# A change to a kernel

A Trainium2 kernel in raw Bass. Each change is traced through the code before it is run; then its result is given, and at the end why.

## The inputs

From the reference program:

~~~python
kernel_name = 'mk_xattn_seq_d4_seqx_r8_68c3e7'
~~~

The reference program's inputs, by name, type and shape:

~~~text
x: float32 [32, 64, 256]
ctx_2048: float32 [32, 64, 256]
mask_1x1xSxS2_fc1: float32 [1, 1, 64, 64]
mask_Bx1xSxS2_ff1: float32 [32, 1, 64, 64]
mask_BxS2_ik0: int32 [32, 64]
L0_xattn_ln1_s: float32 [256]
L0_xattn_ln1_b: float32 [256]
L0_xattn_w_qkv: float32 [256, 768]
L0_xattn_b_qkv: float32 [768]
L0_xattn_w_ao: float32 [256, 256]
L0_xattn_b_ao: float32 [256]
L0_xattn_ln2_s: float32 [256]
L0_xattn_ln2_b: float32 [256]
L0_xattn_w_q: float32 [256, 256]
L0_xattn_b_q: float32 [256]
L0_xattn_w_kv: float32 [256, 512]
L0_xattn_b_kv: float32 [512]
L0_xattn_w_co: float32 [256, 256]
L0_xattn_b_co: float32 [256]
L0_xattn_ln3_s: float32 [256]
L0_xattn_ln3_b: float32 [256]
L0_xattn_w1: float32 [256, 1024]
L0_xattn_b1: float32 [1024]
L0_xattn_w2: float32 [1024, 256]
L0_xattn_b2: float32 [256]
L1_xattn_q_w: float32 [256, 256]
L1_xattn_q_b: float32 [256]
L1_xattn_kv_w: float32 [256, 512]
L1_xattn_kv_b: float32 [512]
L1_xattn_out_w: float32 [256, 256]
L1_xattn_out_b: float32 [256]
L1_xattn_postnorm_w: float32 [256]
L1_xattn_mlp_w1: float32 [256, 1024]
L1_xattn_mlp_b1: float32 [1024]
L1_xattn_mlp_w2: float32 [1024, 256]
L1_xattn_mlp_b2: float32 [256]
L2_xattn_ln1_scale: float32 [256]
L2_xattn_ln1_offset: float32 [256]
L2_xattn_wq1: float32 [256, 2048]
L2_xattn_bq1: float32 [2048]
L2_xattn_wk1: float32 [256, 2048]
L2_xattn_bk1: float32 [2048]
L2_xattn_wv1: float32 [256, 2048]
L2_xattn_bv1: float32 [2048]
L2_xattn_wo1: float32 [2048, 256]
L2_xattn_bo1: float32 [256]
L2_xattn_bias_k1: float32 [1, 1, 16, 128]
L2_xattn_bias_v1: float32 [1, 1, 16, 128]
L2_xattn_ln2_scale: float32 [256]
L2_xattn_ln2_offset: float32 [256]
L2_xattn_wq2: float32 [256, 2048]
L2_xattn_bq2: float32 [2048]
L2_xattn_wk2: float32 [256, 2048]
L2_xattn_bk2: float32 [2048]
L2_xattn_wv2: float32 [256, 2048]
L2_xattn_bv2: float32 [2048]
L2_xattn_wo2: float32 [2048, 256]
L2_xattn_bo2: float32 [256]
L2_xattn_bias_k2: float32 [1, 1, 16, 128]
L2_xattn_bias_v2: float32 [1, 1, 16, 128]
L2_xattn_ln_mlp_scale: float32 [256]
L2_xattn_ln_mlp_offset: float32 [256]
L2_xattn_w_fc1: float32 [256, 1024]
L2_xattn_b_fc1: float32 [1024]
L2_xattn_w_fc2: float32 [1024, 256]
L2_xattn_b_fc2: float32 [256]
L3_xattn_ln1_w: float32 [256]
L3_xattn_ln1_b: float32 [256]
L3_xattn_ln2_w: float32 [256]
L3_xattn_ln2_b: float32 [256]
L3_xattn_maa_x: float32 [256]
L3_xattn_maa_w1: float32 [256, 160]
L3_xattn_maa_w2: float32 [5, 32, 256]
L3_xattn_maa_stack: float32 [5, 256]
L3_xattn_time_decay: float32 [256]
L3_xattn_decay_w1: float32 [256, 64]
L3_xattn_decay_w2: float32 [64, 256]
L3_xattn_faaaa: float32 [32, 8]
L3_xattn_Wr: float32 [256, 256]
L3_xattn_Wk: float32 [256, 256]
L3_xattn_Wv: float32 [256, 256]
L3_xattn_Wg: float32 [256, 256]
L3_xattn_Wo: float32 [256, 256]
L3_xattn_gn_w: float32 [256]
L3_xattn_gn_b: float32 [256]
L3_xattn_ffn_maa_k: float32 [256]
L3_xattn_ffn_maa_r: float32 [256]
L3_xattn_ffn_Wk: float32 [256, 256]
L3_xattn_ffn_Wr: float32 [256, 256]
L3_xattn_ffn_Wv: float32 [256, 256]
~~~

## The kernel

This version passes the check below. Parts that the changes do not touch are left out, as marked.

~~~python
import numpy as np
from contextlib import ExitStack
import concourse.bass as bass
from concourse import mybir
F32 = mybir.dt.float32
I32 = mybir.dt.int32
ALU = mybir.AluOpType
ACT = mybir.ActivationFunctionType
AX = mybir.AxisListType
BATCH, SEQ, DIM = 32, 64, 256
P = 128
PER_TILE = P // SEQ
TILES = BATCH // PER_TILE
ROUNDS = TILES // 2
DC = DIM // P
HIDDEN = 4 * DIM
HC = HIDDEN // P
HEADS, HEAD = 16, 16
PAIRS = HEADS // 2
MASKED = 10000.0
MINUS_INF = -1.0e30
# ... lines 22 to 24 left out
        self.sem, self.engine, self.per_round, self.n = sem, engine, per_round, 0
        self.loop_pass = None
    def begin(self, n=0):
        self.n = n
    def mark(self, instruction):
        self.n += 1
        return instruction.then_inc(self.sem, 1)
    def wait(self, i):
        through = i if self.loop_pass is None else self.loop_pass
        self.engine.wait_ge(self.sem, through * self.per_round + self.n)
    def check(self, ahead=0):
        n = self.n - ahead
        assert n == self.per_round, f"links per round: {n}, stated {self.per_round}"
def count(i, per_round, k):
    return i * per_round + k + 1
# ... lines 40 to 57 left out
        links.loop_pass = 0
# ... lines 59 to 104 left out
WIDE = 128
L2_VECTOR_LINKS = HEADS * 4
# ... lines 107 to 144 left out
        def sb(name, shape, dtype=F32):
            return held.enter_context(nc.sbuf_tensor("l0_" + name, shape, dtype))
# ... lines 147 to 159 left out
        pad = [sb(f"pad{s}", [P, 1]) for s in range(2)]
        minus_half = sb("minus_half", [P, 1])
        xn = [sb(f"xn{s}", [P, DIM]) for s in range(2)]
        hT = [sb(f"hT{s}", [P, DC, P]) for s in range(2)]
        cT = [sb(f"cT{s}", [P, DC, P]) for s in range(2)]
        qT = [sb(f"qT{s}", [P, DC, P]) for s in range(2)]
        kT = [sb(f"kT{s}", [P, DC, 2, P]) for s in range(2)]
        vp = [sb(f"vp{s}", [P, PER_TILE, PAIRS, 2, HEAD + 1]) for s in range(2)]
        probs = [sb(f"probs{s}", [P, 4, 2 * DC, SEQ]) for s in range(2)]
        row_max = [sb(f"row_max{s}", [P, HEADS]) for s in range(2)]
        pT = [sb(f"pT{s}", [P, PAIRS, P]) for s in range(2)]
        inv_sum = [sb(f"inv_sum{s}", [P, HEADS]) for s in range(2)]
# ... lines 172 to 177 left out
        ps_s = held.enter_context(nc.psum_tensor("l0_ps_s", [P, 4, BANK], F32))
        ps_a = [held.enter_context(nc.psum_tensor(f"l0_ps_a{s}", [P, BANK], F32)) for s in range(2)]
        ps_b = [held.enter_context(nc.psum_tensor(f"l0_ps_b{s}", [P, BANK], F32)) for s in range(2)]
        x_loaded = [sem(f"x_loaded{s}") for s in range(2)]
# ... lines 182 to 185 left out
        set_up = sem("set_up")
        scores_read = sem("scores_read")
        vector_set_up = sem("vector_set_up")
        vector_step = sem("vector_step")
# ... lines 190 to 193 left out
        hT_ready = [sem(f"hT_ready{s}") for s in range(2)]
        cT_in_psum = [sem(f"cT_in_psum{s}") for s in range(2)]
        cT_ready = [sem(f"cT_ready{s}") for s in range(2)]
        k_in_psum = [sem(f"k_in_psum{s}") for s in range(2)]
        v_in_psum = [sem(f"v_in_psum{s}") for s in range(2)]
        q_in_psum = [sem(f"q_in_psum{s}") for s in range(2)]
        q_ready = [sem(f"q_ready{s}") for s in range(2)]
        k_ready = [sem(f"k_ready{s}") for s in range(2)]
        v_ready = [sem(f"v_ready{s}") for s in range(2)]
        s_in_psum = [sem(f"s_in_psum{s}") for s in range(2)]
        s_masked = [sem(f"s_masked{s}") for s in range(2)]
        shifted = [sem(f"shifted{s}") for s in range(2)]
        p_ready = [sem(f"p_ready{s}") for s in range(2)]
        pT_in_psum = [sem(f"pT_in_psum{s}") for s in range(2)]
        pT_lo_ready = [sem(f"pT_lo_ready{s}") for s in range(2)]
        pT_hi_ready = [sem(f"pT_hi_ready{s}") for s in range(2)]
        o_in_psum = [sem(f"o_in_psum{s}") for s in range(2)]
# ... lines 211 to 219 left out
        wq = [w["l0_w_qkv"][:, :, 0:DIM], w["l0_w_q"][:, :, :]]
        wk = [w["l0_w_qkv"][:, :, DIM:2 * DIM], w["l0_w_kv"][:, :, 0:DIM]]
        wv = [w["l0_w_qkv"][:, :, 2 * DIM:3 * DIM], w["l0_w_kv"][:, :, DIM:2 * DIM]]
        wo = [w["l0_w_ao"], w["l0_w_co"]]
        w1, w2 = w["l0_w1"], w["l0_w2"]
        scale = HEAD ** -0.5
# ... lines 226 to 278 left out
            def residual(n):
                return lambda i, s: residual_with_bias(n, s, x_tile[s] if n == 0 else res[s], ("l0_b_ao", "l0_b_co", "l0_b2")[n])
# ... lines 281 to 291 left out
            def queries(i, a, s):
                act.wait_ge(q_in_psum[s], count(i, 2, a))
                for c in range(DC):
                    last = nc.scalar.activation(qT[s][:, c, :], ps_b[s][:, c * P:(c + 1) * P], ACT.Identity,
                                                bias=col(f"l0_bq{a}", c), scale=1.0)
                last.then_inc(q_ready[s], 1)
# ... lines 298 to 305 left out
            def exponentials(i, a, s):
                for half in range(2):
                    groups = probs[s][:, 2 * half:2 * half + 2]
                    act.wait_ge(shifted[s], count(i, 4, 2 * a + half))
                    nc.scalar.activation(groups, groups, ACT.Exp).then_inc(p_ready[s], 1)
            def probs_transposed(i, a, s):
                act.wait_ge(pT_in_psum[s], count(i, 4, 2 * a))
                nc.scalar.activation(pT[s][:, 0:PAIRS // 2, :], ps_a[s][:].rearrange("k (h q) -> k h q", q=P),
                                     ACT.Copy).then_inc(pT_lo_ready[s], 1)
# ... lines 315 to 381 left out
                def maxima(scores, tops):
                    links.mark(nc.vector.tensor_reduce(tops, scores, AX.X, ALU.max))
# ... lines 384 to 395 left out
            def probs_transposed(i, a, s):
                dve.wait_ge(pT_in_psum[s], count(i, 4, 2 * a + 1))
                nc.vector.tensor_copy(pT[s][:, PAIRS // 2:, :], ps_b[s][:].rearrange("k (h q) -> k h q", q=P)
                                      ).then_inc(pT_hi_ready[s], 1)
# ... lines 400 to 440 left out
            def context(i, s):
                pe.wait_ge(c_loaded[s], count(i, 1, 0) * 16)
                for c in range(DC):
                    last = nc.tensor.transpose(ps_b[s][:, c * P:(c + 1) * P], c_tile[s][:, c * P:(c + 1) * P], ident)
                last.then_inc(cT_in_psum[s], 1)
# ... lines 446 to 544 left out
def resampler_layer(nc, x_in, ctx, key_mask, x_out, w, col, row, ident, parity):
    with ExitStack() as held:
        semaphores, running = [], ExitStack()
        def sb(name, shape, dtype=F32):
            return held.enter_context(nc.sbuf_tensor("l1_" + name, shape, dtype))
# ... lines 550 to 555 left out
        bias = [sb(f"bias{s}", [P, 2 * SEQ]) for s in range(2)]
# ... lines 557 to 560 left out
        pad = [sb(f"pad{s}", [P, 1]) for s in range(2)]
# ... lines 562 to 564 left out
        hT = [sb(f"hT{s}", [P, DC, P]) for s in range(2)]
        srcT = [sb(f"srcT{s}", [P, DC, PER_TILE, 2, SEQ]) for s in range(2)]
        qT = [sb(f"qT{s}", [P, DC, P]) for s in range(2)]
        kT = [sb(f"kT{s}", [P, DC, 2, 2 * P]) for s in range(2)]
        v = [sb(f"v{s}", [P, PER_TILE, HEADS, HEAD + 1]) for s in range(2)]
        probs = [sb(f"probs{s}", [P, 4, 2 * DC, 2 * SEQ]) for s in range(2)]
        row_max = [sb(f"row_max{s}", [P, HEADS]) for s in range(2)]
        pT = [sb(f"pT{s}", [P, HEADS, P]) for s in range(2)]
        inv_sum = [sb(f"inv_sum{s}", [P, HEADS]) for s in range(2)]
# ... lines 574 to 580 left out
        ps_s = held.enter_context(nc.psum_tensor("l1_ps_s", [P, 4, BANK], F32))
        ps_a = [held.enter_context(nc.psum_tensor(f"l1_ps_a{s}", [P, BANK], F32)) for s in range(2)]
        ps_b = [held.enter_context(nc.psum_tensor(f"l1_ps_b{s}", [P, BANK], F32)) for s in range(2)]
        x_loaded = [sem(f"x_loaded{s}") for s in range(2)]
# ... lines 585 to 587 left out
        set_up = sem("set_up")
        scores_read = sem("scores_read")
        vector_step = sem("vector_step")
# ... lines 591 to 594 left out
        hT_ready = [sem(f"hT_ready{s}") for s in range(2)]
# ... lines 596 to 598 left out
        cT_ready = [sem(f"cT_ready{s}") for s in range(2)]
        k_in_psum = [sem(f"k_in_psum{s}") for s in range(2)]
        q_in_psum = [sem(f"q_in_psum{s}") for s in range(2)]
        v_in_psum = [sem(f"v_in_psum{s}") for s in range(2)]
        q_ready = [sem(f"q_ready{s}") for s in range(2)]
        k_ready = [sem(f"k_ready{s}") for s in range(2)]
        v_ready = [sem(f"v_ready{s}") for s in range(2)]
        s_in_psum = [sem(f"s_in_psum{s}") for s in range(2)]
# ... lines 607 to 609 left out
        p_ready = [sem(f"p_ready{s}") for s in range(2)]
        pT_in_psum = [sem(f"pT_in_psum{s}") for s in range(2)]
        pT_lo_ready = [sem(f"pT_lo_ready{s}") for s in range(2)]
        pT_hi_ready = [sem(f"pT_hi_ready{s}") for s in range(2)]
        o_in_psum = [sem(f"o_in_psum{s}") for s in range(2)]
# ... lines 615 to 624 left out
        wq, wk, wv, wo = w["l1_q_w"], w["l1_k_w"], w["l1_v_w"], w["l1_out_w"]
        w1, w2 = w["l1_mlp_w1"], w["l1_mlp_w2"]
        scale = 1.0 / HEAD
# ... lines 628 to 691 left out
            def queries(i, s):
                act.wait_ge(q_in_psum[s], count(i, 1, 0))
                for c in range(DC):
                    last = nc.scalar.activation(qT[s][:, c, :], ps_b[s][:, c * P:(c + 1) * P], ACT.Identity,
                                                bias=col("l1_bq", c), scale=1.0)
                last.then_inc(q_ready[s], 1)
            def values(i, s):
                act.wait_ge(v_in_psum[s], count(i, 1, 0))
                nc.scalar.activation(v[s][:, :, :, 0:HEAD].rearrange("k b h d -> k (b h) d"),
                                     ps_b[s][:].rearrange("k (m d) -> k m d", d=HEAD), ACT.Copy).then_inc(v_ready[s], 1)
            def exponentials(i, s):
                for half in range(2):
                    groups = probs[s][:, 2 * half:2 * half + 2]
                    act.wait_ge(shifted[s], count(i, 2, half))
                    nc.scalar.activation(groups, groups, ACT.Exp).then_inc(p_ready[s], 1)
            def probs_transposed(i, s):
                for half in range(2):
                    act.wait_ge(pT_in_psum[s], count(i, 4, 2 * half))
                    nc.scalar.activation(pT[s][:, 8 * half:8 * half + 4, :], ps_a[s][:].rearrange("k (h q) -> k h q", q=P),
                                         ACT.Copy).then_inc(pT_lo_ready[s], 1)
# ... lines 712 to 778 left out
            def probs_transposed(i, s):
                for half in range(2):
                    dve.wait_ge(pT_in_psum[s], count(i, 4, 2 * half + 1))
                    nc.vector.tensor_copy(pT[s][:, 8 * half + 4:8 * half + 8, :], ps_b[s][:].rearrange("k (h q) -> k h q", q=P)
                                          ).then_inc(pT_hi_ready[s], 1)
# ... lines 784 to 807 left out
        def _(pe):
# ... lines 809 to 819 left out
            def context(i, s):
                pe.wait_ge(c_loaded[s], count(i, 1, 0) * 16)
                for c in range(DC):
                    last = nc.tensor.transpose(ps_b[s][:, c * P:(c + 1) * P], c_tile[s][:, c * P:(c + 1) * P], ident)
                last.then_inc(cT_in_psum[s], 1)
# ... lines 825 to 886 left out
            def project_out(i, s):
                pe.wait_ge(aT_ready[s], count(i, 1, 0))
                for k in range(DC):
                    last = nc.tensor.matmul(ps_a[s][:, 0:DIM], aT[s][:, k, :], wo[:, k, :],
                                            start=(k == 0), stop=(k == DC - 1))
                last.then_inc(y_in_psum[s], 1)
# ... lines 893 to 915 left out
class Normed:
    def __init__(self, nc, sb, sem, x_tile, ps_x, scale_of, bias_of, ident):
        self.nc, self.x_tile, self.ps_x, self.scale_of, self.bias_of, self.ident = nc, x_tile, ps_x, scale_of, bias_of, ident
        self.stats = [sb(f"stats{u}", [P, 6]) for u in range(2)]
        self.pad = [sb(f"pad{u}", [P, 1]) for u in range(2)]
# ... lines 921 to 925 left out
        self.hT = sb("hT", [P, DC, 2 * P])
        self.x_loaded = sem("x_loaded")
# ... lines 928 to 931 left out
        self.xT_in_psum = sem("xT_in_psum")
        self.hT_ready = sem("hT_ready")
    def variances(self, dve, r):
        nc = self.nc
        dve.wait_ge(self.x_loaded, count(r, 1, 0) * 16)
        for u in range(2):
            nc.vector.bn_stats(self.stats[u][:], self.x_tile[:, u, :]).then_inc(self.norm_step, 1)
        for u in range(2):
            dve.wait_ge(self.norm_step, count(r, 4, u))
            nc.vector.memset(self.pad[u][:], 0.0)
            nc.vector.bn_aggr(self.mean_var[u][:], self.stats[u][:]).then_inc(self.norm_step, 1)
        for u in range(2):
            dve.wait_ge(self.norm_step, count(r, 4, 2 + u))
            nc.vector.tensor_scalar(self.var_eps[u][:], self.mean_var[u][:, 1:2], LN_EPS, None, ALU.add
                                    ).then_inc(self.var_ready, 1)
    def inverse_deviations(self, pool, r):
        for u in range(2):
            pool.wait_ge(self.var_ready, count(r, 2, u))
            self.nc.gpsimd.tensor_tensor(self.rstd[u][:], self.var_eps[u][:], self.minus_half[:], ALU.pow
                                         ).then_inc(self.rstd_ready, 1)
    def normalised(self, dve, r):
        for u in range(2):
            dve.wait_ge(self.rstd_ready, count(r, 2, u))
            self.nc.vector.tensor_scalar(self.xn[:, u, :], self.x_tile[:, u, :], self.mean_var[u][:, 0:1], self.rstd[u][:],
                                         ALU.subtract, ALU.mult).then_inc(self.xn_ready, 1)
    def transposed(self, pe, r):
        for u in range(2):
            pe.wait_ge(self.xn_ready, count(r, 2, u))
            for c in range(DC):
                last = self.nc.tensor.transpose(self.ps_x[:, (c * 2 + u) * P:(c * 2 + u + 1) * P],
                                                self.xn[:, u, c * P:(c + 1) * P], self.ident)
        last.then_inc(self.xT_in_psum, 1)
    def scaled(self, act, r):
        act.wait_ge(self.xT_in_psum, count(r, 1, 0))
        for c in range(DC):
            last = self.nc.scalar.activation(self.hT[:, c, :], self.ps_x[:, c * 2 * P:(c + 1) * 2 * P], ACT.Identity,
                                             bias=self.bias_of(c), scale=self.scale_of(c))
        last.then_inc(self.hT_ready, 1)
def wide_attention(nc, a, x_in, ctx, x_out, w, col, row, ident, prefetch=None):
    with ExitStack() as held:
        semaphores, running = [], ExitStack()
        def sb(name, shape, dtype=F32):
            return held.enter_context(nc.sbuf_tensor(f"l2a{a}_" + name, shape, dtype))
        def sem(name):
            semaphores.append(held.enter_context(nc.semaphore(f"l2a{a}_" + name)))
            return semaphores[-1]
# ... lines 978 to 984 stand in the diff
        x_tile = sb("x_tile", [P, 2, DIM])
# ... lines 986 to 1009 stand in the diff
        x_loaded, c_loaded, stored = norm.x_loaded, sem("c_loaded"), sem("stored")
        set_up = sem("set_up")
        gap_ready = sem("gap_ready")
        folded_in_psum = sem("folded_in_psum")
        folded_ready = sem("folded_ready")
        vector_step = sem("vector_step")
        cT_in_psum = sem("cT_in_psum")
        cT_ready = sem("cT_ready")
        q_in_psum, q_ready = sem("q_in_psum"), sem("q_ready")
        k_in_psum, k_ready = sem("k_in_psum"), sem("k_ready")
        learned_key_ready = sem("learned_key_ready")
        v_in_psum, v_ready = sem("v_in_psum"), sem("v_ready")
        s_in_psum = sem("s_in_psum")
        shift_ready = sem("shift_ready")
        exp_ready = sem("exp_ready")
        p_ready = sem("p_ready")
        learned_ready = sem("learned_ready")
        pT_in_psum, pT_ready = sem("pT_in_psum"), sem("pT_ready")
        o_in_psum, o_ready = sem("o_in_psum"), sem("o_ready")
        learnedT_in_psum, learnedT_ready = sem("learnedT_in_psum"), sem("learnedT_ready")
        y_in_psum = sem("y_in_psum")
        y_ready = sem("y_ready")
        sums_read = sem("sums_read")
# ... lines 1033 to 1048 stand in the diff
            sp.dma_start(c_tile[:], rows_of(ctx, 0)).then_inc(c_loaded, 16)
            sp.dma_start(x_tile[:], rows_of(x_in, 0)).then_inc(x_loaded, 16)
            sp.sem_inc(stored, 16)
            if prefetch:
                prefetch(sp)
            with sp.Fori(0, ROUNDS - 1) as i:
                sp.wait_ge(cT_in_psum, count(i, 1, 0))
                sp.nop()
                sp.dma_start(c_tile[:], rows_of(ctx, i * ROUND + ROUND)).then_inc(c_loaded, 16)
                sp.wait_ge(res_b_ready, count(i, 2, 1))
                sp.wait_ge(norm.xn_ready, count(i, 2, 1))
                sp.nop()
                sp.dma_start(x_tile[:], rows_of(x_in, i * ROUND + ROUND)).then_inc(x_loaded, 16)
                sp.wait_ge(y_ready, count(i, 2, 1))
                sp.nop()
                sp.dma_start(rows_of(x_out, i * ROUND), y_out[:]).then_inc(stored, 16)
            sp.wait_ge(y_ready, 2 * ROUNDS)
            sp.dma_start(rows_of(x_out, (ROUNDS - 1) * ROUND), y_out[:]).then_inc(stored, 16)
            sp.wait_ge(stored, 16 * (ROUNDS + 1))
        @block.gpsimd
        def _(pool):
# ... lines 1070 to 1180 stand in the diff
                dve.wait_ge(stored, (i + 1) * 16)
                for u in range(2):
                    last = nc.vector.tensor_tensor(y_out[:, u, :], ps_y[:, u * DIM:(u + 1) * DIM], res_b[:, u, :], ALU.add)
# ... lines 1184 to 1208 stand in the diff
            nc.vector.tensor_tensor(gap_columns[:, 0:(HEADS - 1) * (ONES + 2) + 1:ONES + 2], bias_v, bv, ALU.subtract
                                    ).then_inc(gap_ready, 1)
            nc.vector.tensor_copy(gap_columns[:, ONES:HEADS * (ONES + 1):ONES + 1], bv).then_inc(gap_ready, 1)
# ... lines 1212 to 1223 stand in the diff
                pe.wait_ge(c_loaded, count(r, 1, 0) * 16)
                for c in range(DC):
                    for u in range(2):
# ... lines 1227 to 1325 stand in the diff
    with ExitStack() as held:
        semaphores, running = [], ExitStack()
        def sb(name, shape, dtype=F32):
            return held.enter_context(nc.sbuf_tensor("l2m_" + name, shape, dtype))
# ... lines 1330 to 1332 left out
        ROUND = 2 * P
        x_tile = sb("x_tile", [P, 2, DIM])
        res_b = sb("res_b", [P, 2, DIM])
        hidT = sb("hidT", [P, HC, ROUND])
        y_out = sb("y_out", [P, 2, DIM])
        ps_hid = [held.enter_context(nc.psum_tensor(f"l2m_ps_hid{j}", [P, BANK], F32)) for j in range(4)]
        ps_y, ps_x = (held.enter_context(nc.psum_tensor("l2m_ps_" + n, [P, BANK], F32)) for n in "yx")
        norm = Normed(nc, sb, sem, x_tile, ps_x, lambda c: col("l2_ln2_s", c), lambda c: col("l2_ln2_b", c), ident)
        x_loaded, stored = norm.x_loaded, sem("stored")
        set_up = sem("set_up")
# ... lines 1343 to 1346 left out
        sums_read = sem("sums_read")
        def rows_of(dram, first):
            return dram[bass.ds(first, ROUND), :].rearrange("(u p) d -> p u d", p=P)
        def rounds(engine, body):
            with engine.Fori(0, ROUNDS - 1) as i:
                body(i, True)
            body(ROUNDS - 1, False)
        block = running.enter_context(nc.Block())
        @block.sync
        def _(sp):
            sp.dma_start(x_tile[:], rows_of(x_in, 0)).then_inc(x_loaded, 16)
# ... lines 1358 to 1360 left out
            with sp.Fori(0, ROUNDS - 1) as i:
                sp.wait_ge(res_b_ready, count(i, 2, 1))
                sp.wait_ge(norm.xn_ready, count(i, 2, 1))
                sp.nop()
                sp.dma_start(x_tile[:], rows_of(x_in, i * ROUND + ROUND)).then_inc(x_loaded, 16)
                sp.wait_ge(y_ready, count(i, 2, 1))
                sp.nop()
                sp.dma_start(rows_of(x_out, i * ROUND), y_out[:]).then_inc(stored, 16)
            sp.wait_ge(y_ready, 2 * ROUNDS)
            sp.dma_start(rows_of(x_out, (ROUNDS - 1) * ROUND), y_out[:]).then_inc(stored, 16)
            sp.wait_ge(stored, 16 * (ROUNDS + 1))
        @block.gpsimd
        def _(pool):
            nc.gpsimd.memset(norm.minus_half[:], -0.5).then_inc(set_up, 1)
            pool.wait_ge(set_up, 1)
            norm.inverse_deviations(pool, 0)
            def body(i, more):
                pool.wait_ge(sums_read, count(i, 1, 0))
# ... lines 1379 to 1384 left out
        def _(act):
            def body(i, more):
                for j in range(4):
                    act.wait_ge(hid_in_psum, count(i, 4, j))
                    for c in range(2):
                        last = nc.scalar.activation(hidT[:, 2 * j + c, :], ps_hid[j][:, c * ROUND:(c + 1) * ROUND], ACT.Gelu,
                                                    bias=col("l2_b_fc1", 2 * j + c), scale=1.0)
# ... lines 1392 to 1397 left out
        def _(dve):
            def add_residual(i):
# ... lines 1400 to 1407 left out
            def body(i, more):
# ... lines 1409 to 1443 left out
def recurrent_layer(nc, x_in, ctx, x_out, w, col, ident, select, head_of):
    with ExitStack() as held:
        semaphores, running = [], ExitStack()
        def sb(name, shape, dtype=F32):
            return [held.enter_context(nc.sbuf_tensor(f"l3_{name}{s}", shape, dtype)) for s in range(2)]
# ... lines 1449 to 1453 left out
        NB = PER_TILE
# ... lines 1455 to 1460 left out
        pad = sb("pad", [P, 1])
# ... lines 1462 to 1475 left out
        kT, vT, rT, gT = (sb(n, [P, DC, P]) for n in ("kT", "vT", "rT", "gT"))
# ... lines 1477 to 1491 left out
        x_loaded, rows_loaded, state_loaded, stored = (both(n) for n in ("x_loaded", "rows_loaded", "state_loaded", "stored"))
        set_up = sem("set_up")
        vector_step = sem("vector_step")
# ... lines 1495 to 1497 left out
        xT_in_psum, xnT_ready = both("xT_in_psum"), both("xnT_ready")
# ... lines 1499 to 1503 left out
        k_in_psum, k_ready = both("k_in_psum"), both("k_ready")
        v_in_psum, v_ready = both("v_in_psum"), both("v_ready")
# ... lines 1506 to 1527 left out
        one = lambda i: count(i, 1, 0)
# ... lines 1529 to 1885 left out
            def attended(i, s):
                pe.wait_ge(att_ready[s], one(i))
                transposed(banks[s][2], att[s]).then_inc(attT_in_psum[s], 1)
            def project_out(i, s):
                pe.wait_ge(gated_ready[s], one(i))
                tokens_out(banks[s][3], w["l3_Wo"], gated[s]).then_inc(y_in_psum[s], 1)
# ... lines 1892 to 1909 left out
def program(nc, dram, x_out, layers=(0, 1, 2, 3)):
    with ExitStack() as held:
        def sb(name, shape):
            return held.enter_context(nc.sbuf_tensor(name, shape, F32))
        cols = sb("cols", [P, NCOLS])
        rows = sb("rows", [P, NROWS * DIM])
        ident = sb("ident", [P, P])
# ... lines 1917 to 1920 left out
        col = lambda name, c, n=1: cols[:, COL_AT[name] + c:COL_AT[name] + c + n]
# ... lines 1922 to 2016 left out
    for weights in LAYER_WEIGHTS:
# ... lines 2018 to 2035 left out
~~~

## The check

Each version is built for the chip and then run in the instruction-level simulator with its race detector on. The run must end, and the outputs must be finite and agree with the reference within bounds. A version can fail by a data race, a semaphore race, a deadlock, NaN or inf, wrong values, a read of memory that it has not written, or a refusal by the build. The simulator fills memory that was never written with NaN and refuses most reads of bytes that still belong to an earlier tile.

## Change 1, to the kernel above

~~~diff
--- before.py
+++ after.py
@@ -978,7 +978,9 @@
         def bank(name):
             return held.enter_context(nc.psum_tensor(f"l2a{a}_ps_" + name, [P, BANK], F32))
         ROUND = 2 * P
-        KEYS = P + 1
+        NU, NB = 2, PER_TILE
+        PAIR = HEADS // 2
+        KEYS = SEQ + 1
         ONES = 2 * HEADS
         scale = WIDE ** -0.5
         wq, wk, wv, wo = (w[f"l2_{n}{a + 1}"] for n in ("wq", "wk", "wv", "wo"))
@@ -986,24 +988,23 @@
         c_tile = sb("c_tile", [P, 2, DIM])
         one = sb("one", [P, 1])
         cT = sb("cT", [P, DC, ROUND])
-        qT = sb("qT", [P, ROUND])
-        kT = sb("kT", [P, 2, KEYS])
-        v = [[sb(f"v{g}{u}", [P, 4 * WIDE]) for u in range(2)] for g in range(2)]
-        other_sequence = sb("other_sequence", [P, KEYS])
-        probs = [sb(f"probs{u}", [P, KEYS]) for u in range(2)]
-        pad = [sb(f"carrier{u}", [P, 1]) for u in range(2)]
-        row_max = [sb(f"row_max{u}", [P, 1]) for u in range(2)]
-        shift = [sb(f"shift{u}", [P, 1]) for u in range(2)]
-        row_sum = [sb(f"row_sum{u}", [P, 1]) for u in range(2)]
-        inv_sum = [sb(f"inv_sum{u}", [P, 1]) for u in range(2)]
-        learned = [sb(f"learned{u}", [P, P]) for u in range(2)]
-        learnedT = sb("learnedT", [P, 2, P])
-        pT = sb("pT", [P, 2, P])
-        oT = sb("oT", [P, 2, P])
+        qT = sb("qT", [P, 2, ROUND])
+        kT = sb("kT", [P, 2, NB * NU, KEYS])
+        v = [[sb(f"v{g}{b}", [P, 4 * WIDE]) for b in range(NB)] for g in range(2)]
+        exps = sb("exps", [P, 2 * NU, KEYS])
+        probs = sb("probs", [P, 2 * NU, SEQ])
+        row_max = sb("row_max", [P, 2 * NU])
+        shift = sb("shift", [P, 2 * NU])
+        row_sum = sb("row_sum", [P, 2 * NU])
+        inv_sum = sb("inv_sum", [P, 2 * NU])
+        learned = sb("learned", [P, NU, P])
+        learnedT = sb("learnedT", [P, NU, P])
+        pT = sb("pT", [P, 2 * NB, NU, SEQ])
+        oT = sb("oT", [P, 2, NU, NB, SEQ])
         res_b = sb("res_b", [P, 2, DIM])
         y_out = sb("y_out", [P, 2, DIM])
         value_gap = sb("value_gap", [P, HEADS, ONES + 1])
-        gap_out = sb("gap_out", [ONES + 1, DIM])
+        gap_out = sb("gap_out", [P, DIM])
         ps_q, ps_k, ps_v, ps_s, ps_p, ps_o, ps_y, ps_x = (bank(n) for n in "qkvspoyx")
         norm = Normed(nc, sb, sem, x_tile, ps_x, lambda c: col(f"l2_ln{a}_s", c), lambda c: col(f"l2_ln{a}_b", c), ident)
         hT = norm.hT
@@ -1033,16 +1034,29 @@
         res_b_ready = sem("res_b_ready")
         def rows_of(dram, first):
             return dram[bass.ds(first, ROUND), :].rearrange("(u p) d -> p u d", p=P)
-        def per_head(i, h):
-            return count(i, HEADS, h)
-        def per_head_tile(i, h, u):
-            return count(i, 2 * HEADS, h * 2 + u)
-        def value_event(i, g, u):
-            return count(i, 8, g * 2 + u)
-        def rounds(engine, body):
+        def per_pair(i, p):
+            return count(i, PAIR, p)
+        def value_event(i, g, b):
+            return count(i, 2 * 4, g * 2 + b)
+        def slots(engine, slot, end):
+            def body(i, more):
+                def pair(p):
+                    if p < PAIR:
+                        return i, p
+                    return (i + 1, p - PAIR) if more else None
+                for j in range(PAIR):
+                    slot(i, j, pair(j + 2), pair(j + 1), (i, j), more)
+                end(i, more)
+            slot(0, -2, (0, 0), None, None, True)
+            slot(0, -1, (0, 1), (0, 0), None, True)
             with engine.Fori(0, ROUNDS - 1) as i:
                 body(i, True)
             body(ROUNDS - 1, False)
+        def value_block(i, j, more):
+            g, b = divmod(j + 3, 2)
+            if g < 4:
+                return i, g, b
+            return (i + 1, g - 4, b) if more else None
         block = running.enter_context(nc.Block())
         @block.sync
         def _(sp):
@@ -1070,111 +1084,119 @@
             nc.gpsimd.memset(norm.minus_half[:], -0.5).then_inc(set_up, 1)
             nc.gpsimd.memset(one[:], 1.0).then_inc(set_up, 1)
             nc.gpsimd.memset(value_gap[:], 0.0).then_inc(set_up, 1)
-            nc.gpsimd.memset(other_sequence[:], 0.0).then_inc(set_up, 1)
-            for u in range(2):
-                nc.gpsimd.memset(learned[u][:], 0.0).then_inc(set_up, 1)
+            nc.gpsimd.memset(gap_out[:], 0.0).then_inc(set_up, 1)
+            nc.gpsimd.memset(learned[:], 0.0).then_inc(set_up, 1)
+            nc.gpsimd.memset(pT[:], 0.0).then_inc(set_up, 1)
             pool.wait_ge(set_up, 6)
-            for b in range(2):
-                nc.gpsimd.memset(other_sequence[b * SEQ:(b + 1) * SEQ, (1 - b) * SEQ:(2 - b) * SEQ], MINUS_INF).then_inc(set_up, 1)
-            pool.wait_ge(set_up, 8)
-            for u in range(2):
-                nc.gpsimd.memset(learned[u][:, ONES:ONES + 1], 1.0).then_inc(set_up, 1)
-            pool.wait_ge(set_up, 10)
+            nc.gpsimd.memset(learned[:, :, ONES:ONES + 1], 1.0).then_inc(set_up, 1)
+            pool.wait_ge(set_up, 7)
             norm.inverse_deviations(pool, 0)
-            def learned_key(i, h):
-                pool.wait_ge(k_in_psum, per_head(i, h))
-                nc.gpsimd.tensor_tensor(kT[:, :, P:KEYS], col(f"l2_bias_k{a + 1}", h).unsqueeze(1).to_broadcast([P, 2, 1]),
-                                        one[:].unsqueeze(1).to_broadcast([P, 2, 1]), ALU.mult).then_inc(learned_key_ready, 1)
-            def learned_probability(i, h):
-                for u in range(2):
-                    pool.wait_ge(p_ready, per_head_tile(i, h, u))
-                    if h == 0:
-                        pool.wait_ge(sums_read, count(i, 1, 0))
-                    nc.gpsimd.tensor_tensor(learned[u][:, h:h + 1], probs[u][:, P:KEYS], one[:], ALU.mult).then_inc(learned_ready, 1)
-            def body(i, more):
+            def learned_key(i, p):
+                pool.wait_ge(k_in_psum, per_pair(i, p))
+                nc.gpsimd.tensor_tensor(kT[:, :, :, SEQ], col(f"l2_bias_k{a + 1}", 2 * p, 2).unsqueeze(2).to_broadcast([P, 2, NB * NU]),
+                                        one[:].unsqueeze(1).to_broadcast([P, 2, NB * NU]), ALU.mult).then_inc(learned_key_ready, 1)
+            def learned_probability(i, p):
+                pool.wait_ge(exp_ready, count(i, 4 * PAIR, 4 * p + 3))
+                pool.wait_ge(p_ready, per_pair(i, p))
+                if p == 0 and (not isinstance(i, int) or i):
+                    pool.wait_ge(learnedT_in_psum, count(i - 1, 1, 0))
+                nc.gpsimd.tensor_tensor(learned[:, :, 2 * p:2 * p + 2].rearrange("q u h -> q h u"),
+                                        exps[:, :, SEQ].rearrange("q (h u) -> q h u", u=NU),
+                                        inv_sum[:].rearrange("q (h u) -> q h u", u=NU), ALU.mult).then_inc(learned_ready, 1)
+            def residual(i):
                 pool.wait_ge(sums_read, count(i, 1, 0))
+                pool.wait_ge(x_loaded, count(i, 1, 0) * 16)
                 for u in range(2):
                     nc.gpsimd.tensor_tensor(res_b[:, u, :], x_tile[:, u, :], row[f"l2_bo{a + 1}"], ALU.add).then_inc(res_b_ready, 1)
-                for h in range(HEADS + 1):
-                    if h < HEADS:
-                        learned_key(i, h)
-                    if h > 0:
-                        learned_probability(i, h - 1)
-                    if h == HEADS // 2 and more:
-                        norm.inverse_deviations(pool, i + 1)
-            rounds(pool, body)
+            def slot(i, j, made, attended, projected, more):
+                if j == 0:
+                    residual(i)
+                if made:
+                    learned_key(*made)
+                    learned_probability(*made)
+                if j == 3 and more:
+                    norm.inverse_deviations(pool, i + 1)
+            slots(pool, slot, lambda i, more: None)
         @block.scalar
         def _(act):
-            def queries(i, h):
-                act.wait_ge(q_in_psum, per_head(i, h))
-                nc.scalar.activation(qT[:], ps_q[:, 0:ROUND], ACT.Identity, bias=col(f"l2_bq{a + 1}", h), scale=1.0
-                                     ).then_inc(q_ready, 1)
-            def values(i, g, u):
-                act.wait_ge(v_in_psum, value_event(i, g, u))
-                nc.scalar.activation(v[g % 2][u][:], ps_v[:], ACT.Copy).then_inc(v_ready, 1)
-            def exponentials(i, h):
-                for u in range(2):
-                    act.wait_ge(shift_ready, per_head_tile(i, h, u))
-                    nc.scalar.activation(probs[u][:], probs[u][:], ACT.Exp, bias=shift[u][:], scale=scale,
-                                         accum_out=row_sum[u][:]).then_inc(exp_ready, 1)
-            def attended(i, h):
-                act.wait_ge(o_in_psum, per_head(i, h))
-                nc.scalar.activation(oT[:].rearrange("d u q -> d (u q)"), ps_o[:, 0:ROUND], ACT.Copy).then_inc(o_ready, 1)
+            def queries(i, p):
+                act.wait_ge(q_in_psum, per_pair(i, p))
+                for n in range(2):
+                    last = nc.scalar.activation(qT[:, n, :], ps_q[:, n * ROUND:(n + 1) * ROUND], ACT.Identity,
+                                                bias=col(f"l2_bq{a + 1}", 2 * p + n), scale=1.0)
+                last.then_inc(q_ready, 1)
+            def values(i, g, b):
+                act.wait_ge(v_in_psum, value_event(i, g, b))
+                nc.scalar.activation(v[g % 2][b][:], ps_v[:], ACT.Copy).then_inc(v_ready, 1)
+            def exponentials(i, p):
+                act.wait_ge(shift_ready, per_pair(i, p))
+                for m in range(2 * NU):
+                    nc.scalar.activation(exps[:, m, :], ps_s[:, m * KEYS:(m + 1) * KEYS], ACT.Exp, bias=shift[:, m:m + 1], scale=scale,
+                                         accum_out=row_sum[:, m:m + 1]).then_inc(exp_ready, 1)
+            def attended_out(i, p):
+                act.wait_ge(o_in_psum, per_pair(i, p))
+                for n in range(2):
+                    last = nc.scalar.activation(oT[:, n], ps_o[:, n * ROUND:(n + 1) * ROUND].rearrange("d (b u q) -> d u b q", b=NB, u=NU),
+                                                ACT.Copy)
+                last.then_inc(o_ready, 1)
             def learned_transposed(i):
                 act.wait_ge(learnedT_in_psum, count(i, 1, 0))
-                nc.scalar.activation(learnedT[:].rearrange("h u q -> h (u q)"), ps_k[:, 0:ROUND], ACT.Copy
+                nc.scalar.activation(learnedT[:].rearrange("h u q -> h (u q)"), ps_p[:, ROUND:2 * ROUND], ACT.Copy
                                      ).then_inc(learnedT_ready, 1)
-            def body(i, more):
-                for h in range(HEADS + 1):
-                    if h > 0:
-                        exponentials(i, h - 1)
-                    if h < HEADS:
-                        queries(i, h)
-                        g, r = divmod(h, 4)
-                        if r % 2 and g < 3:
-                            values(i, g + 1, r // 2)
-                    elif more:
-                        norm.scaled(act, i + 1)
-                    if h > 0:
-                        attended(i, h - 1)
-                learned_transposed(i)
-                if more:
-                    for u in range(2):
-                        values(i + 1, 0, u)
+            def slot(i, j, made, attended, projected, more):
+                if made:
+                    queries(*made)
+                if j == 5 and more:
+                    norm.scaled(act, i + 1)
+                if made:
+                    exponentials(*made)
+                if attended:
+                    attended_out(*attended)
+                if j == PAIR - 2:
+                    learned_transposed(i)
+                block_of = value_block(i, j, more)
+                if block_of:
+                    values(*block_of)
             norm.scaled(act, 0)
-            for u in range(2):
-                values(0, 0, u)
-            rounds(act, body)
+            values(0, 0, 0)
+            slots(act, slot, lambda i, more: None)
         @block.vector
         def _(dve):
-            links = Links(vector_step, dve, L2_VECTOR_LINKS)
+            links = Links(vector_step, dve, 2 * PAIR)
             def context(r):
                 dve.wait_ge(cT_in_psum, count(r, 1, 0))
-                nc.vector.tensor_copy(cT[:].rearrange("f c t -> f (c t)"), ps_v[:]).then_inc(cT_ready, 1)
-            def keys(i, h):
-                dve.wait_ge(k_in_psum, per_head(i, h))
-                nc.vector.tensor_scalar(kT[:, :, 0:P], ps_k[:, 0:ROUND].rearrange("d (u k) -> d u k", u=2),
-                                        col(f"l2_bk{a + 1}", h), None, ALU.add).then_inc(k_ready, 1)
-            def maxima(i, h):
-                dve.wait_ge(s_in_psum, per_head(i, h))
-                if h > 0:
-                    dve.wait_ge(learned_ready, per_head_tile(i, h - 1, 1))
-                for u in range(2):
-                    nc.vector.memset(pad[u][:], 0.0)
-                    links.mark(nc.vector.tensor_tensor_reduce(
-                        out=probs[u][:], in0=ps_s[:, u * KEYS:(u + 1) * KEYS], in1=other_sequence[:], scale=1.0,
-                        scalar=MINUS_INF, op0=ALU.add, op1=ALU.max, accum_out=row_max[u][:]))
-                    links.wait(i)
-                    nc.vector.tensor_scalar(shift[u][:], row_max[u][:], -scale, None, ALU.mult).then_inc(shift_ready, 1)
-            def normalise(i, h):
-                for u in range(2):
-                    dve.wait_ge(exp_ready, per_head_tile(i, h, u))
-                    links.mark(nc.vector.reciprocal(inv_sum[u][:], row_sum[u][:]))
-                    links.wait(i)
-                    nc.vector.tensor_scalar(probs[u][:], probs[u][:], inv_sum[u][:], None, ALU.mult).then_inc(p_ready, 1)
-            def probs_transposed(i, h):
-                dve.wait_ge(pT_in_psum, per_head(i, h))
-                nc.vector.tensor_copy(pT[:].rearrange("k u q -> k (u q)"), ps_p[:, 0:ROUND]).then_inc(pT_ready, 1)
+                for c in range(DC):
+                    last = nc.vector.tensor_copy(cT[:, c, :].rearrange("f (b u t) -> f u b t", b=NB, u=NU),
+                                                 ps_v[:, c * ROUND:(c + 1) * ROUND].rearrange("f (u b t) -> f u b t", b=NB, u=NU))
+                last.then_inc(cT_ready, 1)
+            def keys(i, p):
+                dve.wait_ge(k_in_psum, per_pair(i, p))
+                for n in range(2):
+                    last = nc.vector.tensor_scalar(kT[:, n, :, 0:SEQ], ps_k[:, n * ROUND:(n + 1) * ROUND].rearrange("d (m k) -> d m k", k=SEQ),
+                                                   col(f"l2_bk{a + 1}", 2 * p + n), None, ALU.add)
+                last.then_inc(k_ready, 1)
+            def maxima(i, p):
+                dve.wait_ge(s_in_psum, per_pair(i, p))
+                before = (i, p - 1) if p else (i - 1, PAIR - 1)
+                links.begin(2 * p)
+                links.mark(nc.vector.tensor_reduce(row_max[:], ps_s[:, 0:2 * NU * KEYS].rearrange("q (m k) -> q m k", k=KEYS), AX.X, ALU.max))
+                links.wait(i)
+                if p or not isinstance(i, int) or i:
+                    dve.wait_ge(learned_ready, per_pair(*before))
+                nc.vector.tensor_scalar(shift[:], row_max[:], -scale, None, ALU.mult).then_inc(shift_ready, 1)
+            def normalise(i, p):
+                dve.wait_ge(exp_ready, count(i, 4 * PAIR, 4 * p + 3))
+                links.begin(2 * p + 1)
+                links.mark(nc.vector.reciprocal(inv_sum[:], row_sum[:]))
+                links.wait(i)
+                nc.vector.tensor_tensor(probs[:], exps[:, :, 0:SEQ], inv_sum[:].unsqueeze(2).to_broadcast([P, 2 * NU, SEQ]), ALU.mult
+                                        ).then_inc(p_ready, 1)
+            def probs_transposed(i, p):
+                dve.wait_ge(pT_in_psum, per_pair(i, p))
+                for u in range(NU):
+                    half = slice(u * SEQ, (u + 1) * SEQ)
+                    last = nc.vector.tensor_copy(pT[half, :, u, :], ps_p[half, 0:ROUND].rearrange("k (m q) -> k m q", q=SEQ))
+                last.then_inc(pT_ready, 1)
             def add_residual(i):
                 dve.wait_ge(y_in_psum, count(i, 1, 0))
                 dve.wait_ge(res_b_ready, count(i, 2, 1))
@@ -1184,25 +1206,21 @@
                     last.then_inc(y_ready, 1)
                 dve.wait_ge(y_ready, count(i, 2, 1))
                 dve.sem_inc(sums_read, 1)
-            def body(i, more):
-                links.begin()
-                for h in range(HEADS + 1):
-                    if h > 0:
-                        maxima(i, h - 1)
-                    if h == HEADS and more:
-                        context(i + 1)
-                    if h > 0:
-                        normalise(i, h - 1)
-                    if h < HEADS:
-                        keys(i, h)
-                    if h > 0:
-                        probs_transposed(i, h - 1)
-                    if h == HEADS // 2 - 1 and more:
-                        dve.wait_ge(norm.xT_in_psum, count(i, 1, 0))
-                        norm.variances(dve, i + 1)
-                    if h == HEADS // 2 + 1 and more:
-                        norm.normalised(dve, i + 1)
-                add_residual(i)
+            def slot(i, j, made, attended, projected, more):
+                if made:
+                    keys(*made)
+                if j == 5 and more:
+                    context(i + 1)
+                if attended:
+                    probs_transposed(*attended)
+                if made:
+                    maxima(*made)
+                    normalise(*made)
+                if j == 2 and more:
+                    dve.wait_ge(norm.xT_in_psum, count(i, 1, 0))
+                    norm.variances(dve, i + 1)
+                if j == 3 and more:
+                    norm.normalised(dve, i + 1)
             dve.wait_ge(set_up, 3)
             gap_columns = value_gap[:].rearrange("p h m -> p (h m)")
             bias_v, bv = (col(f"l2_bias_v{a + 1}", 0, HEADS), col(f"l2_bv{a + 1}", 0, HEADS))
@@ -1212,12 +1230,12 @@
             norm.variances(dve, 0)
             norm.normalised(dve, 0)
             context(0)
-            dve.wait_ge(set_up, 10)
+            dve.wait_ge(set_up, 7)
             dve.wait_ge(folded_in_psum, 1)
-            nc.vector.tensor_copy(gap_out[:], ps_y[0:ONES + 1, 0:DIM]).then_inc(folded_ready, 1)
+            nc.vector.tensor_copy(gap_out[0:ONES + 1, :], ps_y[0:ONES + 1, 0:DIM]).then_inc(folded_ready, 1)
+            dve.wait_ge(folded_ready, 1)
             dve.sem_inc(sums_read, 1)
-            rounds(dve, body)
-            links.check()
+            slots(dve, slot, lambda i, more: add_residual(i))
         @block.tensor
         def _(pe):
             def context(r):
@@ -1227,99 +1245,104 @@
                         last = nc.tensor.transpose(ps_v[:, c * ROUND + u * P:c * ROUND + (u + 1) * P],
                                                    c_tile[:, u, c * P:(c + 1) * P], ident)
                 last.then_inc(cT_in_psum, 1)
-            def project(ps, weights, h, moving, ready):
-                for k in range(DC):
-                    last = nc.tensor.matmul(ps[:, 0:ROUND], weights[:, k, h * WIDE:(h + 1) * WIDE], moving[:, k, :],
-                                            start=(k == 0), stop=(k == DC - 1))
+            def project(ps, weights, p, moving, ready):
+                for n in range(2):
+                    h = 2 * p + n
+                    for k in range(DC):
+                        last = nc.tensor.matmul(ps[:, n * ROUND:(n + 1) * ROUND], weights[:, k, h * WIDE:(h + 1) * WIDE], moving[:, k, :],
+                                                start=(k == 0), stop=(k == DC - 1))
                 last.then_inc(ready, 1)
-            def values(i, g, u):
-                if g == 0 and u == 0:
+            def values(i, g, b):
+                if (g, b) == (0, 0):
                     pe.wait_ge(cT_ready, count(i, 1, 0))
                 else:
-                    pe.wait_ge(v_ready, value_event(i, g, u) - 1)
+                    pe.wait_ge(v_ready, value_event(i, g, b) - 1)
                 for k in range(DC):
-                    last = nc.tensor.matmul(ps_v[:], cT[:, k, u * P:(u + 1) * P],
+                    last = nc.tensor.matmul(ps_v[:], cT[:, k, b * P:(b + 1) * P],
                                             wv[:, k, g * 4 * WIDE:(g + 1) * 4 * WIDE],
                                             start=(k == 0), stop=(k == DC - 1))
                 last.then_inc(v_in_psum, 1)
-            def scores(i, h):
-                pe.wait_ge(q_ready, per_head(i, h))
-                pe.wait_ge(k_ready, per_head(i, h))
-                pe.wait_ge(learned_key_ready, per_head(i, h))
+            def scores(i, p):
+                pe.wait_ge(q_ready, per_pair(i, p))
+                pe.wait_ge(k_ready, per_pair(i, p))
+                pe.wait_ge(learned_key_ready, per_pair(i, p))
+                for n in range(2):
+                    for u in range(NU):
+                        m = n * NU + u
+                        for b in range(NB):
+                            last = nc.tensor.matmul(ps_s[b * SEQ:(b + 1) * SEQ, m * KEYS:(m + 1) * KEYS],
+                                                    qT[:, n, u * P + b * SEQ:u * P + (b + 1) * SEQ], kT[:, n, b * NU + u, :],
+                                                    start=True, stop=True)
+                last.then_inc(s_in_psum, 1)
+            def transpose_probs(i, p):
+                pe.wait_ge(p_ready, per_pair(i, p))
+                for n in range(2):
+                    last = nc.tensor.transpose(ps_p[:, n * P:(n + 1) * P], probs[:, n * NU:(n + 1) * NU, :].rearrange("q u k -> q (u k)"), ident)
+                last.then_inc(pT_in_psum, 1)
+            def attend(i, p):
+                g, first = divmod(2 * p, 4)
+                pe.wait_ge(pT_ready, per_pair(i, p))
+                if first == 0:
+                    pe.wait_ge(v_ready, value_event(i, g, 1))
+                for n in range(2):
+                    for b in range(NB):
+                        last = nc.tensor.matmul(ps_o[:, n * ROUND + b * P:n * ROUND + (b + 1) * P],
+                                                v[g % 2][b][:, (first + n) * WIDE:(first + n + 1) * WIDE],
+                                                pT[:, n * NB + b].rearrange("k u q -> k (u q)"), start=True, stop=True)
+                last.then_inc(o_in_psum, 1)
+            def project_out(i, p):
+                if p == 0:
+                    pe.wait_ge(sums_read, count(i, 1, 0))
+                pe.wait_ge(o_ready, per_pair(i, p))
+                for n in range(2):
+                    for u in range(NU):
+                        nc.tensor.matmul(ps_y[:, u * DIM:(u + 1) * DIM], oT[:, n, u].rearrange("d b q -> d (b q)"), wo[:, 2 * p + n, :],
+                                         start=(p == 0 and n == 0 and u == 0), stop=False, skip_group_check=True)
+            def learned_value(i):
+                pe.wait_ge(learned_ready, per_pair(i, PAIR - 1))
                 for u in range(2):
-                    last = nc.tensor.matmul(ps_s[:, u * KEYS:(u + 1) * KEYS], qT[:, u * P:(u + 1) * P], kT[:, u, :],
-                                            start=True, stop=True)
-                last.then_inc(s_in_psum, 1)
-            def transpose_probs(i, h):
-                for u in range(2):
-                    pe.wait_ge(p_ready, per_head_tile(i, h, u))
-                    last = nc.tensor.transpose(ps_p[:, u * P:(u + 1) * P], probs[u][:, 0:P], ident)
-                last.then_inc(pT_in_psum, 1)
-            def attend(i, h):
-                g, r = divmod(h, 4)
-                pe.wait_ge(pT_ready, per_head(i, h))
-                if r == 0:
-                    pe.wait_ge(v_ready, value_event(i, g, 1))
-                for u in range(2):
-                    last = nc.tensor.matmul(ps_o[:, u * P:(u + 1) * P], v[g % 2][u][:, r * WIDE:(r + 1) * WIDE],
-                                            pT[:, u, :], start=True, stop=True)
-                last.then_inc(o_in_psum, 1)
-            def project_out(i, h):
-                if h == 0:
-                    pe.wait_ge(sums_read, count(i, 1, 0))
-                pe.wait_ge(o_ready, per_head(i, h))
-                for u in range(2):
-                    nc.tensor.matmul(ps_y[:, u * DIM:(u + 1) * DIM], oT[:, u, :], wo[:, h, :],
-                                     start=(h == 0 and u == 0), stop=False, skip_group_check=True)
-            def learned_value(i):
-                pe.wait_ge(learned_ready, per_head_tile(i, HEADS - 1, 1))
-                for u in range(2):
-                    last = nc.tensor.transpose(ps_k[:, u * P:(u + 1) * P], learned[u][:], ident)
+                    last = nc.tensor.transpose(ps_p[:, ROUND + u * P:ROUND + (u + 1) * P], learned[:, u, :], ident)
                 last.then_inc(learnedT_in_psum, 1)
             def add_learned_value(i):
                 pe.wait_ge(learnedT_ready, count(i, 1, 0))
                 for u in range(2):
-                    last = nc.tensor.matmul(ps_y[:, u * DIM:(u + 1) * DIM], learnedT[0:ONES + 1, u, :], gap_out[:],
+                    last = nc.tensor.matmul(ps_y[:, u * DIM:(u + 1) * DIM], learnedT[:, u, :], gap_out[:],
                                             start=False, stop=True, skip_group_check=True)
                 last.then_inc(y_in_psum, 1)
-            def body(i, more):
-                pe.wait_ge(norm.hT_ready, count(i, 1, 0))
-                for h in range(HEADS):
-                    project(ps_k, wk, h, cT, k_in_psum)
-                    project(ps_q, wq, h, hT, q_in_psum)
-                    if h >= 1:
-                        transpose_probs(i, h - 1)
-                    if h >= 2:
-                        project_out(i, h - 2)
-                    g, r = divmod(h, 4)
-                    if r % 2 and g < 3:
-                        values(i, g + 1, r // 2)
-                    scores(i, h)
-                    if h >= 1:
-                        attend(i, h - 1)
-                if more:
+            def slot(i, j, made, attended, projected, more):
+                if made:
+                    if made[1] == 0:
+                        pe.wait_ge(norm.hT_ready, count(made[0], 1, 0))
+                    project(ps_k, wk, made[1], cT, k_in_psum)
+                    project(ps_q, wq, made[1], hT, q_in_psum)
+                if j == 5 and more:
+                    pe.wait_ge(v_ready, value_event(i, 3, 1))
                     context(i + 1)
                     norm.transposed(pe, i + 1)
-                project_out(i, HEADS - 2)
-                transpose_probs(i, HEADS - 1)
-                if more:
-                    values(i + 1, 0, 0)
-                attend(i, HEADS - 1)
-                learned_value(i)
-                if more:
-                    values(i + 1, 0, 1)
-                project_out(i, HEADS - 1)
-                add_learned_value(i)
+                if j == PAIR - 1 and attended:
+                    pe.wait_ge(learnedT_ready, count(i, 1, 0))
+                if attended:
+                    transpose_probs(*attended)
+                if projected:
+                    project_out(*projected)
+                if made:
+                    scores(*made)
+                if attended:
+                    attend(*attended)
+                if j == PAIR - 2:
+                    learned_value(i)
+                block_of = value_block(i, j, more)
+                if block_of:
+                    values(*block_of)
             pe.wait_ge(gap_ready, 2)
             for h in range(HEADS):
                 last = nc.tensor.matmul(ps_y[0:ONES + 1, 0:DIM], value_gap[:, h, :], wo[:, h, :], start=(h == 0), stop=(h == HEADS - 1))
             last.then_inc(folded_in_psum, 1)
             context(0)
             norm.transposed(pe, 0)
-            for u in range(2):
-                values(0, 0, u)
+            values(0, 0, 0)
             pe.wait_ge(folded_ready, 1)
-            rounds(pe, body)
+            slots(pe, slot, lambda i, more: add_learned_value(i))
         running.close()
         cleared(nc, semaphores)
 def wide_mlp(nc, x_in, x_out, w, col, row, ident, prefetch=None):
~~~

### Trace

1. Hunks in order.
- Constants: `NU, NB = 2, PER_TILE` (2, 2), `PAIR` 8, `KEYS` 129 to 65.
- SBUF: `qT`, `kT`, `probs`, `pT`, `oT`, `learned`, `gap_out` reshaped, `exps` new; `other_sequence` and the pads go.
- Helpers: `per_pair`, `value_event`, a skewed `slots`, `value_block`.
- Pool: set_up counts 6 and 7, learned key and probability per pair, `residual` at j=0.
- ACT: two heads per step, Exp read from `ps_s`, learned transposes read from `ps_p`.
- DVE: `cT` reordered, `tensor_reduce`, `links` positions, diagonal copy into `pT`.
- PE: 64-row score matmuls, transposes of pairs, `learned_value` into `ps_p[:, ROUND:]`, new slot order.

2. Schedule. BATCH 32 gives ROUNDS 8. Slot j makes pair j+2, attends j+1 and projects j. The prelude runs j=-2 (made 0) and j=-1 (made 1, attended 0). Middle round: j=6 makes (i+1,0), j=7 makes (i+1,1), and the next round starts with made 2, so no pair is skipped. Last round: j=6 has made None, attended 7; j=7 only projects 7.

3. Value blocks. `divmod(j + 3, 2)` gives (0,1) at -2, (1,0) at -1, (1,1) at 0, on to (3,1) at 4, then (i+1,0,0), (0,1), (1,0) at 5, 6, 7. With `values(0, 0, 0)` before the slots, each of 8 comes once. Attend of pairs 0, 2, 4, 6 at j=-1, 1, 3, 5 waits block (g,1) made at -2, 0, 2, 4. Is a live `v` overwritten? Group 2 goes into v[0] from j=1; group 0's last attend is j=0, earlier on PE, and ACT waits `v_in_psum`. Group 0 of the next round at j=5 follows group 2's last attend at j=4; group 1 at j=7 follows pair 7 at j=6. Matmuls complete in program order by the Trainium skill's TensorE page, so `v_in_psum` covers those reads.

4. Layout. `cT` becomes (b u t), so `ps_k` splits into m=b*NU+u and `kT[:, n, b * NU + u, :]` selects sequence b of tile u. Scores put queries of b at partitions 64b, columns 65m, m=n*2+u: 260 columns, one bank. Both halves of all 260 are written. The second `start=True` clears bits of groups already finished, harmless. `probs` transposed gives partitions (u k), columns n*128+b*64+q; the copies fill `pT[half, :, u, :]`, and the rest stays at the memset's zero. `v` block b has partitions (u t), so `ps_o` holds (b u q) and `oT[:, n]` is stored as (u b q). `project_out` reads (b q), which are the x rows. The values match, and the mask is unneeded because each score block holds one sequence.

5. Learned key. Columns 2p, 2p+1 of `learned` get exps times inv_sum; column 32 is 1. `value_gap` holds bias_v minus bv at m=h and bv at m=32. The contraction now has 128 rows: are rows 33..127 finite? `gap_out` and `learned` are memset; DVE waits `set_up` 7 before writing rows 0:33, and PE waits `folded_ready`. Six memsets and one more give 7. Closed.

6. Pair buffers. `exps`, `inv_sum`: Pool reads for p may lag; DVE waits `learned_ready` of `before` ahead of shift(p+1), so ACT's Exp and the next reciprocal follow. `row_sum` is protected by the same chain, reciprocal(p) coming before p_ready(p). `ps_s`: scores(p+1) follows transpose_probs(p), which waits p_ready(p), and that follows the fourth exp_ready. `probs`: normalise(p+1) follows s_in_psum(p+1), issued by PE after transpose_probs(p). `kT` and `qT`: projection p+1 is issued after scores(p). `pT` and `oT`: transpose_probs(p+1) comes after attend(p), and attend(p+1) after project_out(p). `ps_o`: project_out(j) waits o_ready(j) before attend(j+1).

7. Links. Reduce goes from 2p to 2p+1, reciprocal from 2p+1 to 2p+2; 16 per round, matching `2 * PAIR`. For (i+1,0) the wait is 16(i+1)+1, exactly the 17th increment when i=0. exp_ready wait: 32i+4p+4, four increments per pair. Same-engine read-after-write needs this wait by the Trainium skill's VectorE page, and `links.wait(i)` stands before both consumers.

8. `ps_p` shared by pair and learned transposes. Could PE write the upper half while DVE reads the lower? At j=6 attend(i,7) waits pT_ready(7) before `learned_value`. ACT then reads; at j=7 PE waits `learnedT_ready` before transpose_probs(i+1,0). In the last round no such transposes remain. The bank is never shared at one time. `learned` for (i+1,0) is written after `learnedT_in_psum` count i+1, and that read was issued with learned_ready(i,7).

9. Round change at j=5. PE projects pair 7, last reader of old `cT` and `hT`, waits v_ready(i,3,1), made at j=4, then writes `ps_v` and `ps_x`. DVE copies to `cT`; values(i+1,0,0) waits cT_ready. The first key projection of the new round is j=6, after that wait on PE; `made[1] == 0` waits hT_ready. variances(i+1) at j=2 waits xT_in_psum(i), and normalised at j=3 finds rstd from Pool at j=3, where Pool waits p_ready(5), issued by DVE earlier in the slot.

10. Cycles. Pool at j=0 waits sums_read i+1; DVE gives it after add_residual(i-1), which needs res_b(i-1), given a round earlier, and PE's add_learned_value. The prelude skips the residual. At j=6 Pool waits learnedT_in_psum; PE reaches it through scores(i+1,0), which needs learned_key, issued before the Pool wait, and maxima(i+1,0) needs learned_ready(i,7). ACT reaches learned_transposed after Exp(i+1,0) and attended_out(7), both fed. SP's x load for i+1 needs res_b_ready(i), given at Pool j=0, ahead of DVE's j=2 wait. Pool's last sums_read wait is 8, met by the initial one and seven rounds. No cycle.

11. `res_b` is rewritten only after sums_read, which follows y_ready. `ps_y` restarts in project_out(i,0) after sums_read i+1; the start only for n=0, u=0 leaves u=1 to overwrite on cleared bits.

12. Legality. Pool touches only SBUF; DVE slices start at partitions 0 and 64 on both sides; every PSUM write is fp32. Operands have at most three free dims. SBUF grows by 1024+1048+1024+1024 for `qT`, `kT`, `pT`, `oT`, plus 2064 for `exps` and `probs`, less 1548: about 4.6 KB per partition. The weights' total is in left-out lines, so the sum cannot be formed.

13. Weighing. No fault was found. The riskiest new access is the learned transposes in the pair bank `ps_p`, closed by `pe.wait_ge(pT_ready, per_pair(i, p))` before and `pe.wait_ge(learnedT_ready, count(i, 1, 0))` after. Residual risk is SBUF space. The forecast is a pass.

Verdict before the run: it passes the check (chance of passing: 85 in 100).

### Result

The version passed the check. It also gave the right result on a Trainium2 chip.

## Why change 1 passed

A near version failed with a data race:

~~~text
PsumBankConflict: PSUM bank conflict (core 0): Activation READ(l2a0_ps_v) and the earlier PE WRITE(l2a0_ps_v) both use PSUM bank 2, partitions 0-31, and nothing orders them: the earlier instruction is PE instruction #4411 and engine Activation is only synchronized with PE instructions through #4400.
Prior Instruction I-4186 :  PE Matmult out=[dt.float32@l2a0_ps_v_set+256:[[512, 128], [1, 128]]] in=[dt.float32@ident_set:[[128, 128], [1, 128]], dt.float32@l2a0_c_tile_set+128:[[512, 128], [1, 128]]] start_tensor_calc=True stop_tensor_calc=True is_transpose=True tile_size=(128, 128) tile_position=(0, 0) 
[cut]
~~~

From that version to this one:

~~~diff
--- before.py
+++ after.py
@@ -1099,6 +1099,6 @@
                 pool.wait_ge(exp_ready, count(i, 4 * PAIR, 4 * p + 3))
                 pool.wait_ge(p_ready, per_pair(i, p))
-                if p == 0:
-                    pool.wait_ge(sums_read, count(i, 1, 0))
+                if p == 0 and (not isinstance(i, int) or i):
+                    pool.wait_ge(learnedT_in_psum, count(i - 1, 1, 0))
                 nc.gpsimd.tensor_tensor(learned[:, :, 2 * p:2 * p + 2].rearrange("q u h -> q h u"),
                                         exps[:, :, SEQ].rearrange("q (h u) -> q h u", u=NU),
@@ -1153,5 +1153,5 @@
                 if attended:
                     attended_out(*attended)
-                if j == PAIR - 1:
+                if j == PAIR - 2:
                     learned_transposed(i)
                 block_of = value_block(i, j, more)
@@ -1317,6 +1317,9 @@
                     project(ps_q, wq, made[1], hT, q_in_psum)
                 if j == 5 and more:
+                    pe.wait_ge(v_ready, value_event(i, 3, 1))
                     context(i + 1)
                     norm.transposed(pe, i + 1)
+                if j == PAIR - 1 and attended:
+                    pe.wait_ge(learnedT_ready, count(i, 1, 0))
                 if attended:
                     transpose_probs(*attended)
@@ -1327,5 +1330,5 @@
                 if attended:
                     attend(*attended)
-                if j == PAIR - 1:
+                if j == PAIR - 2:
                     learned_value(i)
                 block_of = value_block(i, j, more)
~~~

The tightest place is bank `ps_v` at slot j=5. `values` puts block (3,1) there at j=4, and Activation copies it out with `nc.scalar.activation(v[g % 2][b][:], ps_v[:], ACT.Copy)`. One slot later, `context(i + 1)` transposes the next context into the same bank.

This version first executes `pe.wait_ge(v_ready, value_event(i, 3, 1))`, a wait for 8i+8. Activation's eighth value copy of the round must therefore be complete.

The near version lacks that line. Its next wait on `v_ready` is in `attend` of pair 6, which slot j=5 issues after `context`. The message fits: the PE write is a transpose of `l2a0_c_tile_set` with `ident_set`, and it conflicts with `Activation READ(l2a0_ps_v)`. Activation is synchronized with PE only through #4400, and the write is #4411. The reading instruction is not printed, but the copy in `values` is the only Activation instruction in the code that reads `ps_v`.

Before the change, `attend` of head 12 waited for block (3,1) inside the head loop, ahead of `context(i + 1)`.

The deciding rule is the Trainium skill's PSUM page: two engines may not use one bank and quadrant at once, a read against a TensorE write included. The message reports that same conflict.

The trace in hindsight. The forecast was right. Step 9 decided it: it places block (3,1) at j=4 and closes the rewrite of `ps_v` with the `v_ready` wait before `context(i + 1)`, the line whose absence goes with the near version's conflict. Step 3 supplies the schedule that makes this count right. Step 13 ranks the learned transposes in `ps_p` as riskiest; the run of the near version shows `ps_v` failing first. The pass and the chip result settle the doubt about SBUF space that step 12 left to unprinted lines. The terms that step 12 lists sum to 4636 bytes per partition; the small statistics tiles, which it leaves out, add a net 24 bytes by their shapes.

To carry over. When a software pipeline is re-skewed and one PSUM bank serves two purposes, find the wait that covers the last read by the other engine and check that it is still issued before the new write, not later in the same slot.
